# Rework of the Q/K preparation pipeline (PSUM placement, engine split, two-block lag) and simpler semaphores around the output and K buffers

A Trainium2 kernel in raw Bass, reviewed for correctness before it was run.

## The reference

~~~python
import numpy as np
import jax
import jax.numpy as jnp
def _softmax(x, axis=-1):
    return jax.nn.softmax(x, axis=axis)
def _gelu(x):
    return jax.nn.gelu(x, approximate=True)
def _silu(x):
    return jax.nn.silu(x)
def _sigmoid(x):
    return jax.nn.sigmoid(x)
def _layernorm(x, axis=-1, eps=1e-5):
    m = jnp.mean(x, axis=axis, keepdims=True)
    v = jnp.var(x, axis=axis, keepdims=True)
    return (x - m) / jnp.sqrt(v + eps)
def _scatter_add(tgt, idx, src, axis=0):
    return tgt.at[idx].add(src)
def _segment_sum(src, seg, n):
    return jax.ops.segment_sum(src, seg, n)
kernel_name = 'mk_adj_resnorm_d1_adj_256_a2fd0e'
def setup_inputs(seed: int = 0):
    np.random.seed(seed)
    _w = jnp.asarray
    def _rec_inputs():
        import jax
        import jax.numpy as jnp
        _gk = jax.random.key(seed)
        x = -0.0005207 + 1.001 * jax.random.normal(jax.random.fold_in(_gk, 1), (8192, 256), jnp.float32)
        _a = jax.random.bernoulli(jax.random.fold_in(_gk, 2), 0.000976562, (8192, 8192))
        _a = jnp.logical_or(_a, jnp.swapaxes(_a, -1, -2))
        _a = jnp.logical_or(_a, jnp.eye(8192, dtype=bool))
        adj = _a.astype(jnp.int32)
        return x, adj
    x, adj = _rec_inputs()
    def _L0_gnn_setup():
        import jax, jax.numpy as jnp
        import numpy as np
        N, D, H = (8192, 256, 128)
        KEEP_RATIO = 0.5
        TEMP = 1.0
        COS_EPS = 0.0001
        NEG = -9000000000000000.0
        def _cos_normalize(x):
            n = jnp.linalg.norm(x, axis=-1, keepdims=True)
            return x / jnp.maximum(n, COS_EPS)
        key = jax.random.key(seed)
        k1, k2, k3, k4 = jax.random.split(key, 4)
        features = jax.random.normal(k1, (N, D), dtype=jnp.float32)
        adj = jax.random.randint(k2, (N, N), 0, 2, dtype=jnp.int32)
        Wq = jax.random.normal(k3, (H, D), dtype=jnp.float32) * 0.001
        Wk = jax.random.normal(k4, (H, D), dtype=jnp.float32) * 0.001
        return {'features': features, 'adj': adj, 'Wq': Wq, 'Wk': Wk}
    _L0_gnn_all = _L0_gnn_setup()
    _L0_gnn_in = {k: v for k, v in _L0_gnn_all.items() if k in ('Wq', 'Wk', )}
    del _L0_gnn_all
    return {
        "x": x,
        "adj": adj,
        "L0_gnn_Wq": _L0_gnn_in["Wq"],
        "L0_gnn_Wk": _L0_gnn_in["Wk"],
    }
def reference(x, adj, L0_gnn_Wq, L0_gnn_Wk):
    import jax
    import jax.numpy as jnp
    def _L0_gnn_ref(features, adj, Wq, Wk):
        import jax, jax.numpy as jnp
        import numpy as np
        N, D, H = (8192, 256, 128)
        KEEP_RATIO = 0.5
        TEMP = 1.0
        COS_EPS = 0.0001
        NEG = -9000000000000000.0
        def _cos_normalize(x):
            n = jnp.linalg.norm(x, axis=-1, keepdims=True)
            return x / jnp.maximum(n, COS_EPS)
        Qn = _cos_normalize(features @ Wq.T)
        Kn = _cos_normalize(features @ Wk.T)
        raw_att = Kn @ Qn.T
        att = jnp.where(adj > 0, raw_att, NEG) * TEMP
        att = jax.nn.softmax(att, axis=1)
        prop_fea = att @ features
        adj_mask = (jnp.sum(adj, axis=1) > 0).astype(features.dtype)[:, None]
        prop_fea = adj_mask * prop_fea + (1.0 - adj_mask) * features
        return (1.0 - KEEP_RATIO) * prop_fea + KEEP_RATIO * features
    x = _layernorm(x + _L0_gnn_ref(x, adj, L0_gnn_Wq, L0_gnn_Wk), axis=-1)
    return x
_drawn_inputs = setup_inputs
def setup_inputs(seed=0):
    import zlib
    import numpy as np
    out = dict(_drawn_inputs(seed))
    spreads = {}
    factors = {}
    for name, (base, spread) in spreads.items():
        noise = np.random.default_rng([zlib.crc32(name.encode()), seed]).standard_normal(out[name].shape)
        drawn = base * np.exp(spread * noise) if base else spread * noise
        out[name] = jnp.asarray(drawn.astype(out[name].dtype))
    for name, factor in factors.items():
        out[name] = (out[name] * factor).astype(out[name].dtype)
    return out
~~~

## The kernel before

This version passed the check below.

~~~python
from contextlib import ExitStack
import concourse.bass as bass
from concourse import mybir
FP32, FP16 = mybir.dt.float32, mybir.dt.float16
INT32, INT8 = mybir.dt.int32, mybir.dt.int8
ALU, ACT, AX = mybir.AluOpType, mybir.ActivationFunctionType, mybir.AxisListType
def adjacency_attention(nc, x, adj, w_q, w_k, out):
    N, D = x.shape
    H = w_q.shape[0]
    P = 128
    QUADS, LANES = 4, 32
    TB = 4
    BLOCKS = N // (P * TB)
    ROWS = P * TB
    DH = D // P
    XW = D + 1
    STEP = 2
    STEPS = N // P // STEP
    CHUNK_STEPS = 4
    CHUNKS = STEPS // CHUNK_STEPS
    CW = N // QUADS // CHUNKS
    GROUPS = ROWS // LANES
    HALF = CW // 2
    TURN = 8
    LAG = 2
    EB = 4
    TOTAL = BLOCKS * STEPS
    SCALE = 16.0
    NORM_MIN_SQ = 1e-4 ** 2
    EPS = 1e-5
    LOAD = 16 * QUADS
    x_tiles = x.rearrange("(q b c t) d -> b q c (t d)", q=QUADS, b=BLOCKS, c=LANES, t=TB)
    out_tiles = out.rearrange("(q b c t) d -> b q c (t d)", q=QUADS, b=BLOCKS, c=LANES, t=TB)
    adj_tiles = adj.rearrange("(r b c t) (q x w) -> b x q c t r w",
                              r=QUADS, b=BLOCKS, c=LANES, t=TB, q=QUADS, x=CHUNKS, w=CW)
    k_store = nc.dram_tensor("k_split", (BLOCKS, P, 2 * ROWS), FP16, kind="Internal").ap()
    ctx = ExitStack()
    with ctx:
        def sb(name, shape, dt):
            return ctx.enter_context(nc.sbuf_tensor(name, shape, dt))
        def sem(name):
            return ctx.enter_context(nc.semaphore(name))
        xh = sb("xh", [P, N // P, XW], FP16)
        xl = sb("xl", [P, N // P, D], FP16)
        qh = sb("qh", [P, N], FP16)
        ql = sb("ql", [P, N], FP16)
        kk = sb("kk", [P, 2, 2 * ROWS], FP16)
        raw = [sb(f"raw{i}", [P, GROUPS, CW], INT32) for i in range(2)]
        packed = sb("packed", [P, 2, GROUPS, HALF], INT8)
        mask = sb("mask", [P, 2, ROWS, TB], INT8)
        ex = sb("ex", [P, EB, STEP * ROWS], FP32)
        ph = sb("ph", [P, EB, STEP * ROWS], FP16)
        pl = sb("pl", [P, EB, STEP * ROWS], FP16)
        acc_s = sb("acc_s", [P, TB, XW], FP32)
        x_row = sb("x_row", [P, TB, D], FP32)
        y = sb("y", [P, TB, D], FP32)
        ident = sb("ident", [P, P], FP32)
        minus_half = sb("minus_half", [P, 2 * TB], FP32)
        w_nat = sb("w_nat", [P, 2, D], FP32)
        w_t = sb("w_t", [P, DH, 2 * H], FP32)
        ss = sb("ss", [P, 2 * TB], FP32)
        ss_c = sb("ss_c", [P, 2 * TB], FP32)
        rn = sb("rn", [P, 2 * TB], FP32)
        half_m = sb("half_m", [P, TB], FP32)
        r_max = sb("r_max", [P, TB], FP32)
        r_inv = sb("r_inv", [P, TB], FP32)
        r_half = sb("r_half", [P, TB], FP32)
        x_fac = sb("x_fac", [P, TB], FP32)
        stats = sb("stats", [P, TB, 6], FP32)
        mean = sb("mean", [P, TB], FP32)
        diff = sb("diff", [P, TB], FP32)
        diff_sq = sb("diff_sq", [P, TB], FP32)
        var_sum = sb("var_sum", [P, TB], FP32)
        var_mean = sb("var_mean", [P, TB], FP32)
        var_e = sb("var_e", [P, TB], FP32)
        rstd = sb("rstd", [P, TB], FP32)
        xs = [x_row, y]
        xt = ex[:, 0, :]
        sq = ex[:, 1, :]
        qkn = ex[:, 2, :]
        k_split = [ph[:, i, :] for i in range(2)]
        acc = ctx.enter_context(nc.psum_tensor("acc", [P, TB, 512], FP32))
        sc = ctx.enter_context(nc.psum_tensor("sc", [P, 2, STEP, ROWS], FP32))
        xt_p = acc[:, 0:2, :].rearrange("p a (t d) -> p (a t) d", d=D)
        qk_p = acc[:, 2:4, :].rearrange("p a (t h) -> p (a t) h", h=2 * H)
        w_loaded, w_tr, w_ready = sem("w_loaded"), sem("w_tr"), sem("w_ready")
        const_set, ident_set = sem("const_set"), sem("ident_set")
        xs_loaded = [sem("xs_loaded0"), sem("xs_loaded1")]
        x_transposed, xt_copied, projected = sem("x_transposed"), sem("xt_copied"), sem("projected")
        squared, summed, clamped, rn_ready = sem("squared"), sem("summed"), sem("clamped"), sem("rn_ready")
        normed, qk_transposed, split_hi, split_lo = sem("normed"), sem("qk_transposed"), sem("split_hi"), sem("split_lo")
        x_hi, x_lo = sem("x_hi"), sem("x_lo")
        k_stored = [sem("k_stored0"), sem("k_stored1")]
        adj_loaded = [sem("adj_loaded0"), sem("adj_loaded1")]
        k_loaded = [sem("k_loaded0"), sem("k_loaded1")]
        k_next = sem("k_next")
        FIN = 5 + 3 * TB + 7
        adj_packed, mask_ready = sem("adj_packed"), sem("mask_ready")
        scores_ready, exp_done, masked = sem("scores_ready"), sem("exp_done"), sem("masked")
        hi_done, lo_done, av_done = sem("hi_done"), sem("lo_done"), sem("av_done")
        acc_ready, acc_copied = sem("acc_ready"), sem("acc_copied")
        x_loaded, fin, rstd_ready, y_done, stored = sem("x_loaded"), sem("fin"), sem("rstd_ready"), sem("y_done"), sem("stored")
        block = ctx.enter_context(nc.Block())
        def turns(eng, turn, last_apart=False):
            ends = STEPS - TURN if last_apart else STEPS
            turn(0, 0)
            with_loop(eng, TURN, STEPS, TURN, lambda m: turn(0, m))
            def whole(i):
                turn(i, 0)
                with_loop(eng, TURN, STEPS, TURN, lambda m: turn(i, m))
            with_loop(eng, 1, BLOCKS - 1, 1, whole)
            turn(BLOCKS - 1, 0)
            with_loop(eng, TURN, ends, TURN, lambda m: turn(BLOCKS - 1, m))
            if last_apart:
                turn(BLOCKS - 1, ends)
        def with_loop(eng, start, stop, by, body):
            with eng.Fori(start // by, stop // by) as i:
                body(i * by)
        def wait(eng, s, value):
            if not isinstance(value, int) or value > 0:
                eng.wait_ge(s, value)
        @block.sync
        def _(sp):
            sp.dma_start(w_nat[:, 0, :], w_q).then_inc(w_loaded, 16)
            sp.dma_start(w_nat[:, 1, :], w_k).then_inc(w_loaded, 16)
            def load_x(dst, b, s):
                for q in range(QUADS):
                    sp.dma_start(dst[LANES * q:LANES * (q + 1)].rearrange("p t d -> p (t d)"),
                                 x_tiles[b, q]).then_inc(s, 16)
            def load_adj(i, c, slot):
                for q in range(QUADS):
                    sp.dma_start(raw[slot][LANES * q:LANES * (q + 1)], adj_tiles[i, c, q])\
                      .then_inc(adj_loaded[slot], 16)
            for u in range(2):
                load_x(xs[u], u, xs_loaded[u])
            for c in range(2):
                load_adj(0, c, c)
            def pair(j):
                for u in range(2):
                    b = 2 * j + u
                    sp.wait_ge(x_transposed, b + 1)
                    sp.wait_ge(x_lo, b + 1)
                    load_x(xs[u], b + 2, xs_loaded[u])
                    sp.wait_ge(split_lo, b + 1)
                    sp.wait_ge(split_hi, b + 1)
                    sp.dma_start(k_store[b], k_split[u]).then_inc(k_stored[u], 16)
            with_loop(sp, 0, BLOCKS // 2 - 1, 1, pair)
            for u in range(2):
                b = BLOCKS - 2 + u
                sp.wait_ge(split_lo, b + 1)
                sp.wait_ge(split_hi, b + 1)
                sp.dma_start(k_store[b], k_split[u]).then_inc(k_stored[u], 16)
            for u in range(2):
                sp.wait_ge(k_stored[u], 16 * (BLOCKS // 2))
            for u in range(2):
                sp.dma_start(kk[:, u, :], k_store[u]).then_inc(k_loaded[u], 16)
            sp.wait_ge(x_lo, BLOCKS)
            load_x(x_row, 0, x_loaded)
            def loads(i, c0):
                for u in range(2):
                    c = CHUNKS * i + c0 + u
                    sp.wait_ge(adj_packed, CHUNK_STEPS * (c - 1))
                    load_adj(i, c0 + u, u)
            def store_block(i):
                for q in range(QUADS):
                    sp.dma_start(out_tiles[i, q], y[LANES * q:LANES * (q + 1)].rearrange("p t d -> p (t d)"))\
                      .then_inc(stored, 16)
            with_loop(sp, 2, CHUNKS, 2, lambda c: loads(0, c))
            def later_block(i, more_k=True):
                loads(i, 0)
                loads(i, 2)
                loads(i, 4)
                sp.wait_ge(y_done, TB * i)
                store_block(i - 1)
                load_x(x_row, i, x_loaded)
                if more_k:
                    sp.wait_ge(scores_ready, STEPS * i)
                    nxt = i + 1
                    par = nxt % 2
                    sp.dma_start(kk[:, bass.ds(par, 1), :].rearrange("p a n -> p (a n)"), k_store[nxt])\
                      .then_inc(k_next, 16)
                loads(i, 6)
            with_loop(sp, 1, BLOCKS - 1, 1, later_block)
            later_block(BLOCKS - 1, False)
            sp.wait_ge(y_done, TB * BLOCKS)
            store_block(BLOCKS - 1)
            sp.wait_ge(stored, LOAD * BLOCKS)
        @block.gpsimd
        def _(pool):
            nc.gpsimd.memset(ident[:], 0.0).then_inc(ident_set, 1)
            pool.wait_ge(ident_set, 1)
            nc.gpsimd.affine_select(out=ident[:], in_=ident[:], compare_op=ALU.not_equal, fill=1.0, base=0,
                                    pattern=[[-1, P]], channel_multiplier=1).then_inc(ident_set, 1)
            nc.gpsimd.memset(minus_half[:], -0.5).then_inc(const_set, 1)
            nc.gpsimd.memset(xh[:, :, D:XW], 1.0).then_inc(const_set, 1)
            pool.wait_ge(const_set, 2)
            def pair(j):
                for u in range(2):
                    b = 2 * j + u
                    pool.wait_ge(xs_loaded[u], LOAD * (j + 1))
                    nc.gpsimd.tensor_copy(xh[:, bass.ds(TB * b, TB), 0:D], xs[u][:]).then_inc(x_hi, 1)
                    pool.wait_ge(x_hi, b + 1)
                    nc.gpsimd.tensor_tensor(xl[:, bass.ds(TB * b, TB), :], xs[u][:],
                                            xh[:, bass.ds(TB * b, TB), 0:D], ALU.subtract).then_inc(x_lo, 1)
                    pool.wait_ge(clamped, b + 1)
                    nc.gpsimd.tensor_tensor(rn[:], ss_c[:], minus_half[:], ALU.pow).then_inc(rn_ready, 1)
            with_loop(pool, 0, BLOCKS // 2, 1, pair)
            def rows_std(i):
                pool.wait_ge(fin, FIN * (i + 1))
                nc.gpsimd.tensor_tensor(rstd[:], var_e[:], minus_half[:, 0:TB], ALU.pow).then_inc(rstd_ready, 1)
            with_loop(pool, 0, BLOCKS, 1, rows_std)
        @block.scalar
        def _(act):
            act.wait_ge(w_tr, 1)
            nc.scalar.copy(w_t[:], acc[:, 0, :].rearrange("p (h n) -> p h n", h=DH)).then_inc(w_ready, 1)
            def split(b, u):
                act.wait_ge(qk_transposed, b + 1)
                nc.scalar.copy(qh[:, bass.ds(ROWS * b, ROWS)], sc[:, u, 0, :])
                nc.scalar.copy(k_split[u][:, 0:ROWS], sc[:, u, 1, :]).then_inc(split_hi, 1)
            def prep(j, first=False):
                for u in range(2):
                    b = 2 * j + u
                    act.wait_ge(x_transposed, b + 1)
                    if not (first and u == 0):
                        act.wait_ge(projected, b)
                    nc.scalar.copy(xt, xt_p.rearrange("p t d -> p (t d)")).then_inc(xt_copied, 1)
                    if not (first and u == 0):
                        if not first:
                            act.wait_ge(k_stored[1 - u], 16 * (j - 1 + u))
                        split(b - 1, 1 - u)
                    act.wait_ge(projected, b + 1)
                    if not (first and u == 0):
                        act.wait_ge(summed, b)
                    nc.scalar.activation(sq, qk_p.rearrange("p t h -> p (t h)"), ACT.Square).then_inc(squared, 1)
            prep(0, True)
            with_loop(act, 1, BLOCKS // 2, 1, prep)
            act.wait_ge(k_stored[1], 16 * (BLOCKS // 2 - 1))
            split(BLOCKS - 1, 1)
            def pack(c, slot, p):
                half, part = p // 2, p % 2
                g = GROUPS // 2
                if part == 0:
                    wait(act, mask_ready, CHUNK_STEPS * (c - 1) + 2 * (half + 1))
                nc.scalar.activation(packed[:, half, g * part:g * (part + 1), :],
                                     raw[slot][:, g * part:g * (part + 1), HALF * half:HALF * (half + 1)],
                                     ACT.Sign).then_inc(adj_packed, 1)
            act.wait_ge(adj_loaded[0], LOAD)
            for p in range(4):
                pack(0, 0, p)
            act.wait_ge(split_lo, BLOCKS)
            for u in range(2):
                act.wait_ge(k_stored[u], 16 * (BLOCKS // 2))
            def high(n, slot):
                wait(act, av_done, n - EB + 1)
                act.wait_ge(masked, n + 1)
                nc.scalar.copy(ph[:, slot, :], ex[:, slot, :]).then_inc(hi_done, 1)
            def copy_acc(i):
                wait(act, y_done, TB * i)
                for t in range(TB):
                    if t < TB - 1:
                        act.wait_ge(acc_ready, (TB - 1) * i + t + 1)
                    else:
                        act.wait_ge(av_done, STEPS * (i + 1))
                    nc.scalar.copy(acc_s[:, t, :], acc[:, t, 0:XW]).then_inc(acc_copied, 1)
            def turn(i, m0):
                n0 = STEPS * i + m0
                for s in range(TURN):
                    n = n0 + s
                    act.wait_ge(scores_ready, n + 1)
                    wait(act, lo_done, n - EB + 1)
                    nc.scalar.activation(ex[:, s % EB, :], sc[:, s % 2].rearrange("p a n -> p (a n)"), ACT.Exp,
                                         scale=1.0 / SCALE ** 2).then_inc(exp_done, 1)
                    if not (isinstance(n, int) and n == 0):
                        high(n - 1, (s - 1) % EB)
                    last = isinstance(n, int) and n >= TOTAL - CHUNK_STEPS
                    if not last:
                        slot = 1 - s // CHUNK_STEPS
                        c = CHUNKS * i + _div(m0, CHUNK_STEPS) + s // CHUNK_STEPS + 1
                        if s % CHUNK_STEPS == 0:
                            act.wait_ge(adj_loaded[slot], (LOAD // TURN) * (n0 + (TURN if slot else 2 * TURN)))
                        pack(c, slot, s % CHUNK_STEPS)
                    if isinstance(m0, int) and m0 == 0 and s == LAG - 1 and not (isinstance(i, int) and i == 0):
                        copy_acc(i - 1)
            turns(act, turn, last_apart=True)
            high(TOTAL - 1, (TOTAL - 1) % EB)
            copy_acc(BLOCKS - 1)
        @block.vector
        def _(dve):
            def split(b, u):
                dve.wait_ge(split_hi, b + 1)
                nc.vector.tensor_tensor(ql[:, bass.ds(ROWS * b, ROWS)], sc[:, u, 0, :],
                                        qh[:, bass.ds(ROWS * b, ROWS)], ALU.subtract)
                nc.vector.tensor_tensor(k_split[u][:, ROWS:2 * ROWS], sc[:, u, 1, :], k_split[u][:, 0:ROWS],
                                        ALU.subtract).then_inc(split_lo, 1)
            def prep(j, first=False):
                for u in range(2):
                    b = 2 * j + u
                    dve.wait_ge(squared, b + 1)
                    if not (first and u == 0):
                        dve.wait_ge(rn_ready, b)
                    nc.vector.reduce_sum(ss[:], sq.rearrange("p (a h) -> p a h", h=H), AX.X).then_inc(summed, 1)
                    dve.wait_ge(summed, b + 1)
                    nc.vector.tensor_scalar(ss_c[:], ss[:], NORM_MIN_SQ, SCALE ** -2, ALU.max, ALU.mult)\
                      .then_inc(clamped, 1)
                    if not (first and u == 0):
                        split(b - 1, 1 - u)
                        dve.wait_ge(qk_transposed, b)
                    dve.wait_ge(rn_ready, b + 1)
                    nc.vector.tensor_tensor(qkn.rearrange("p (a h) -> p a h", h=H),
                                            qk_p.rearrange("p t (a h) -> p (t a) h", h=H),
                                            rn[:].unsqueeze(2).to_broadcast([P, 2 * TB, H]), ALU.mult)\
                      .then_inc(normed, 1)
            prep(0, True)
            with_loop(dve, 1, BLOCKS // 2, 1, prep)
            split(BLOCKS - 1, 1)
            def transpose_mask(c, half):
                dve.wait_ge(adj_packed, CHUNK_STEPS * c + 2 * (half + 1))
                wait(dve, masked, CHUNK_STEPS * (c - 1) + 2 * (half + 1))
                nc.vector.transpose(mask[:, half].rearrange("p r b -> p (r b)").bitcast(INT32),
                                    packed[:, half].rearrange("p g w -> p (g w)").bitcast(INT32))\
                  .then_inc(mask_ready, 2)
            def low(n, slot):
                dve.wait_ge(hi_done, n + 1)
                nc.vector.tensor_tensor(pl[:, slot, :], ex[:, slot, :], ph[:, slot, :], ALU.subtract)\
                  .then_inc(lo_done, 1)
            def chained(i, k):
                return FIN * i + k
            def row_factors(i):
                dve.wait_ge(acc_copied, TB * (i + 1))
                sums = acc_s[:, :, D]
                nc.vector.tensor_scalar(half_m[:], sums, 0.0, 0.5, ALU.is_gt, ALU.mult).then_inc(fin, 1)
                nc.vector.tensor_scalar(r_max[:], sums, 1e-30, None, ALU.max).then_inc(fin, 1)
                dve.wait_ge(fin, chained(i, 2))
                nc.vector.tensor_scalar(x_fac[:], half_m[:], -1.0, 2.0, ALU.mult, ALU.add).then_inc(fin, 1)
                nc.vector.reciprocal(r_inv[:], r_max[:]).then_inc(fin, 1)
                dve.wait_ge(fin, chained(i, 4))
                nc.vector.tensor_tensor(r_half[:], r_inv[:], half_m[:], ALU.mult).then_inc(fin, 1)
            def row_sums(i, t):
                k = 5 + 3 * t
                if t == 0:
                    dve.wait_ge(fin, chained(i, 5))
                    dve.wait_ge(x_loaded, LOAD * (i + 1))
                    wait(dve, stored, LOAD * i)
                nc.vector.tensor_scalar(y[:, t, :], x_row[:, t, :], x_fac[:, t:t + 1], None, ALU.mult)\
                  .then_inc(fin, 1)
                dve.wait_ge(fin, chained(i, k + 1))
                nc.vector.scalar_tensor_tensor(y[:, t, :], acc_s[:, t, 0:D], r_half[:, t:t + 1], y[:, t, :],
                                               ALU.mult, ALU.add).then_inc(fin, 1)
                dve.wait_ge(fin, chained(i, k + 2))
                nc.vector.bn_stats(stats[:, t, :], y[:, t, :]).then_inc(fin, 1)
            def row_moments(i):
                k = 5 + 3 * TB
                dve.wait_ge(fin, chained(i, k))
                nc.vector.tensor_tensor(mean[:], stats[:, :, 1], stats[:, :, 4], ALU.add).then_inc(fin, 1)
                nc.vector.tensor_tensor(diff[:], stats[:, :, 1], stats[:, :, 4], ALU.subtract).then_inc(fin, 1)
                nc.vector.tensor_tensor(var_sum[:], stats[:, :, 2], stats[:, :, 5], ALU.add).then_inc(fin, 1)
                dve.wait_ge(fin, chained(i, k + 3))
                nc.vector.scalar_tensor_tensor(diff_sq[:], diff[:], 0.25, diff[:], ALU.mult, ALU.mult).then_inc(fin, 1)
                nc.vector.tensor_scalar(var_mean[:], var_sum[:], 1.0 / D, EPS, ALU.mult, ALU.add).then_inc(fin, 1)
                nc.vector.tensor_scalar(mean[:], mean[:], 0.5, None, ALU.mult).then_inc(fin, 1)
                dve.wait_ge(fin, chained(i, k + 6))
                nc.vector.tensor_tensor(var_e[:], var_mean[:], diff_sq[:], ALU.add).then_inc(fin, 1)
            def row_norm(i, t):
                dve.wait_ge(rstd_ready, i + 1)
                nc.vector.tensor_scalar(y[:, t, :], y[:, t, :], mean[:, t:t + 1], rstd[:, t:t + 1],
                                        ALU.subtract, ALU.mult).then_inc(y_done, 1)
            transpose_mask(0, 0)
            def turn(i, m0):
                n0 = STEPS * i + m0
                for s in range(TURN):
                    n = n0 + s
                    c = CHUNKS * i + _div(m0, CHUNK_STEPS) + s // CHUNK_STEPS
                    q = s % CHUNK_STEPS
                    if q == 0:
                        transpose_mask(c, 1)
                    half, pair = q // 2, q % 2
                    dve.wait_ge(exp_done, n + 1)
                    dve.wait_ge(mask_ready, CHUNK_STEPS * c + 2 * (half + 1))
                    both = ex[:, s % EB, :].rearrange("p (a n) -> p a n", a=STEP)
                    nc.vector.scalar_tensor_tensor(
                        both, mask[:, half, :, STEP * pair:STEP * (pair + 1)].rearrange("p n a -> p a n"), 0.0,
                        both, ALU.is_gt, ALU.mult).then_inc(masked, 1)
                    if not (isinstance(n, int) and n == 0):
                        low(n - 1, (s - 1) % EB)
                    if q == CHUNK_STEPS - 1 and not (isinstance(n, int) and n == TOTAL - 1):
                        transpose_mask(c + 1, 0)
                    if isinstance(m0, int) and m0 == 0 and not (isinstance(i, int) and i == 0):
                        t = s - LAG - 1
                        if t == 0:
                            row_factors(i - 1)
                        if 0 <= t < TB:
                            row_sums(i - 1, t)
                        if t == TB - 1:
                            row_moments(i - 1)
                        if t == TB:
                            for tile in range(TB):
                                row_norm(i - 1, tile)
            turns(dve, turn, last_apart=True)
            low(TOTAL - 1, (TOTAL - 1) % EB)
            row_factors(BLOCKS - 1)
            for t in range(TB):
                row_sums(BLOCKS - 1, t)
            row_moments(BLOCKS - 1)
            for t in range(TB):
                row_norm(BLOCKS - 1, t)
        @block.tensor
        def _(pe):
            pe.wait_ge(ident_set, 2)
            pe.wait_ge(w_loaded, 32)
            for h in range(DH):
                for a in range(2):
                    last = nc.tensor.transpose(acc[:, 0, (2 * h + a) * H:(2 * h + a + 1) * H],
                                               w_nat[:, a, P * h:P * (h + 1)], ident[:])
            last.then_inc(w_tr, 1)
            pe.wait_ge(w_ready, 1)
            def transpose_qk(b, u):
                pe.wait_ge(normed, b + 1)
                for t in range(TB):
                    for a in range(2):
                        last = nc.tensor.transpose(sc[:, u, a, P * t:P * (t + 1)],
                                                   qkn[:, (2 * t + a) * H:(2 * t + a + 1) * H], ident[:])
                last.then_inc(qk_transposed, 1)
            def prep(j, first=False):
                for u in range(2):
                    b = 2 * j + u
                    pe.wait_ge(xs_loaded[u], LOAD * (j + 1))
                    if not (first and u == 0):
                        pe.wait_ge(xt_copied, b)
                    for t in range(TB):
                        for h in range(DH):
                            last = nc.tensor.transpose(xt_p[:, t, P * h:P * (h + 1)],
                                                       xs[u][:, t, P * h:P * (h + 1)], ident[:])
                    last.then_inc(x_transposed, 1)
                    if not (first and u == 0):
                        if not first:
                            pe.wait_ge(split_lo, b - 2)
                        transpose_qk(b - 1, 1 - u)
                    pe.wait_ge(xt_copied, b + 1)
                    for t in range(TB):
                        for h in range(DH):
                            last = nc.tensor.matmul(qk_p[:, t, :], xt[:, t * D + P * h:t * D + P * (h + 1)],
                                                    w_t[:, h, :], start=(h == 0), stop=(h == DH - 1))
                    last.then_inc(projected, 1)
            prep(0, True)
            with_loop(pe, 1, BLOCKS // 2, 1, prep)
            pe.wait_ge(split_lo, BLOCKS - 2)
            transpose_qk(BLOCKS - 1, 1)
            pe.wait_ge(split_lo, BLOCKS)
            pe.wait_ge(x_lo, BLOCKS)
            def scores(n, m0, s, k_off):
                wait(pe, exp_done, n - 1)
                for u in range(STEP):
                    at = P * (STEP * m0 + STEP * s + u)
                    q_hi, q_lo = qh[:, bass.ds(at, P)], ql[:, bass.ds(at, P)]
                    k_hi, k_lo = kk2[:, bass.ds(k_off, ROWS)], kk2[:, bass.ds(k_off + ROWS, ROWS)]
                    place = sc[:, s % 2, u, :]
                    nc.tensor.matmul(place, q_hi, k_hi, start=True, stop=False)
                    nc.tensor.matmul(place, q_hi, k_lo, start=False, stop=False)
                    last = nc.tensor.matmul(place, q_lo, k_hi, start=False, stop=True)
                last.then_inc(scores_ready, 1)
            kk2 = kk[:].rearrange("p a n -> p (a n)")
            def weighted(n, tile0, slot, first, last_step, i=None):
                pe.wait_ge(hi_done, n + 1)
                pe.wait_ge(lo_done, n + 1)
                for t in range(TB):
                    if first and not (isinstance(i, int) and i == 0):
                        pe.wait_ge(acc_copied, TB * (i - 1) + t + 1)
                    for u in range(STEP):
                        xh_u = xh[:, bass.ds(tile0 + u, 1), :].rearrange("p a d -> p (a d)")
                        xl_u = xl[:, bass.ds(tile0 + u, 1), :].rearrange("p a d -> p (a d)")
                        cols = slice(u * ROWS + P * t, u * ROWS + P * (t + 1))
                        nc.tensor.matmul(acc[:, t, 0:XW], ph[:, slot, cols], xh_u,
                                         start=(first and u == 0), stop=False)
                        nc.tensor.matmul(acc[:, t, 0:D], ph[:, slot, cols], xl_u, start=False, stop=False)
                        last = nc.tensor.matmul(acc[:, t, 0:XW], pl[:, slot, cols], xh_u, start=False,
                                                stop=(last_step and u == STEP - 1))
                    if last_step and t < TB - 1:
                        last.then_inc(acc_ready, 1)
                last.then_inc(av_done, 1)
            def turn(i, m0):
                n0 = STEPS * i + m0
                block_start = isinstance(m0, int) and m0 == 0
                if block_start:
                    if isinstance(i, int) and i == 0:
                        pe.wait_ge(k_loaded[0], 16)
                    elif isinstance(i, int) and i == 1:
                        pe.wait_ge(k_loaded[1], 16)
                    else:
                        wait(pe, k_next, 16 * (i - 1))
                k_off = 2 * ROWS * (i % 2)
                for s in range(TURN):
                    scores(n0 + s, m0, s, k_off)
                    if block_start:
                        m = (s - LAG) % STEPS
                        if isinstance(i, int) and i == 0 and s < LAG:
                            continue
                        weighted(n0 + s - LAG, STEP * m, (s - LAG) % EB, m == 0, m == STEPS - 1, i)
                    else:
                        weighted(n0 + s - LAG, STEP * m0 + STEP * (s - LAG), (s - LAG) % EB, False, False)
            turns(pe, turn)
            for n in range(TOTAL - LAG, TOTAL):
                weighted(n, STEP * (n % STEPS), n % EB, False, n == TOTAL - 1)
def _div(v, d):
    return v // d if isinstance(v, int) else v >> (d.bit_length() - 1)
def kernel(x, adj, L0_gnn_Wq, L0_gnn_Wk):
    import numpy as _np
    import concourse.bacc as _bacc
    from concourse import mybir as _mybir
    from concourse.bass_utils import run_bass_kernel_spmd as _run
    nc = _bacc.Bacc("TRN2", target_bir_lowering=False, num_devices=1)
    arrays, args = {}, []
    for name, a in (("x", x), ("adj", adj), ("w_q", L0_gnn_Wq), ("w_k", L0_gnn_Wk)):
        a = _np.ascontiguousarray(a)
        arrays[name] = a
        args.append(nc.dram_tensor(name, a.shape, _mybir.dt.from_np(a.dtype), kind="ExternalInput").ap())
    args.append(nc.dram_tensor("out", arrays["x"].shape, _mybir.dt.float32, kind="ExternalOutput").ap())
    adjacency_attention(nc, *args)
    r = _run(nc, [arrays], core_ids=[0])
    return r.results[0]["out"]
~~~

## The change

The preparation phase is pipelined more deeply. Projections alternate between two PSUM places, transposed Q/K get a place of their own, and the transpose, split and store of a block run two blocks behind its projection. The fp16 high part of x moves from GpSimd to ScalarE, while GpSimd keeps the power and the low part. `k_loaded`/`k_next` are merged into a uniform count, `stored` becomes `y_free` with an initial credit, and the `y_done` wait in `copy_acc` is dropped as implied by other waits.

~~~diff
--- before.py
+++ after.py
@@ -27,8 +27,9 @@
     TOTAL = BLOCKS * STEPS
     SCALE = 16.0
     NORM_MIN_SQ = 1e-4 ** 2
     EPS = 1e-5
+    XL_POOL = True
     LOAD = 16 * QUADS
     x_tiles = x.rearrange("(q b c t) d -> b q c (t d)", q=QUADS, b=BLOCKS, c=LANES, t=TB)
     out_tiles = out.rearrange("(q b c t) d -> b q c (t d)", q=QUADS, b=BLOCKS, c=LANES, t=TB)
     adj_tiles = adj.rearrange("(r b c t) (q x w) -> b x q c t r w",
@@ -81,9 +82,10 @@
         k_split = [ph[:, i, :] for i in range(2)]
         acc = ctx.enter_context(nc.psum_tensor("acc", [P, TB, 512], FP32))
         sc = ctx.enter_context(nc.psum_tensor("sc", [P, 2, STEP, ROWS], FP32))
         xt_p = acc[:, 0:2, :].rearrange("p a (t d) -> p (a t) d", d=D)
-        qk_p = acc[:, 2:4, :].rearrange("p a (t h) -> p (a t) h", h=2 * H)
+        qk_p = [place.rearrange("p a (t h) -> p (a t) h", h=2 * H) for place in (acc[:, 2:4, :], sc[:, 1])]
+        qk_t = sc[:, 0]
         w_loaded, w_tr, w_ready = sem("w_loaded"), sem("w_tr"), sem("w_ready")
         const_set, ident_set = sem("const_set"), sem("ident_set")
         xs_loaded = [sem("xs_loaded0"), sem("xs_loaded1")]
         x_transposed, xt_copied, projected = sem("x_transposed"), sem("xt_copied"), sem("projected")
@@ -91,16 +93,16 @@
         normed, qk_transposed, split_hi, split_lo = sem("normed"), sem("qk_transposed"), sem("split_hi"), sem("split_lo")
         x_hi, x_lo = sem("x_hi"), sem("x_lo")
         k_stored = [sem("k_stored0"), sem("k_stored1")]
         adj_loaded = [sem("adj_loaded0"), sem("adj_loaded1")]
-        k_loaded = [sem("k_loaded0"), sem("k_loaded1")]
+        k_loaded = sem("k_loaded")
         k_next = sem("k_next")
         FIN = 5 + 3 * TB + 7
         adj_packed, mask_ready = sem("adj_packed"), sem("mask_ready")
         scores_ready, exp_done, masked = sem("scores_ready"), sem("exp_done"), sem("masked")
         hi_done, lo_done, av_done = sem("hi_done"), sem("lo_done"), sem("av_done")
         acc_ready, acc_copied = sem("acc_ready"), sem("acc_copied")
-        x_loaded, fin, rstd_ready, y_done, stored = sem("x_loaded"), sem("fin"), sem("rstd_ready"), sem("y_done"), sem("stored")
+        x_loaded, fin, rstd_ready, y_done, y_free = sem("x_loaded"), sem("fin"), sem("rstd_ready"), sem("y_done"), sem("y_free")
         block = ctx.enter_context(nc.Block())
         def turns(eng, turn, last_apart=False):
             ends = STEPS - TURN if last_apart else STEPS
             turn(0, 0)
@@ -118,8 +120,12 @@
                 body(i * by)
         def wait(eng, s, value):
             if not isinstance(value, int) or value > 0:
                 eng.wait_ge(s, value)
+        def x_low(on, eng, b, u):
+            eng.wait_ge(x_hi, b + 1)
+            on.tensor_tensor(xl[:, bass.ds(TB * b, TB), :], xs[u][:], xh[:, bass.ds(TB * b, TB), 0:D],
+                             ALU.subtract).then_inc(x_lo, 1)
         @block.sync
         def _(sp):
             sp.dma_start(w_nat[:, 0, :], w_q).then_inc(w_loaded, 16)
             sp.dma_start(w_nat[:, 1, :], w_k).then_inc(w_loaded, 16)
@@ -134,27 +140,27 @@
             for u in range(2):
                 load_x(xs[u], u, xs_loaded[u])
             for c in range(2):
                 load_adj(0, c, c)
+            def store_k(b, u):
+                sp.wait_ge(split_lo, b + 1)
+                sp.dma_start(k_store[b], k_split[u]).then_inc(k_stored[u], 16)
             def pair(j):
                 for u in range(2):
                     b = 2 * j + u
                     sp.wait_ge(x_transposed, b + 1)
                     sp.wait_ge(x_lo, b + 1)
                     load_x(xs[u], b + 2, xs_loaded[u])
-                    sp.wait_ge(split_lo, b + 1)
-                    sp.wait_ge(split_hi, b + 1)
-                    sp.dma_start(k_store[b], k_split[u]).then_inc(k_stored[u], 16)
-            with_loop(sp, 0, BLOCKS // 2 - 1, 1, pair)
-            for u in range(2):
-                b = BLOCKS - 2 + u
-                sp.wait_ge(split_lo, b + 1)
-                sp.wait_ge(split_hi, b + 1)
-                sp.dma_start(k_store[b], k_split[u]).then_inc(k_stored[u], 16)
+                    if not (isinstance(b, int) and b < 2):
+                        store_k(b - 2, u)
+            pair(0)
+            with_loop(sp, 1, BLOCKS // 2 - 1, 1, pair)
+            for b in range(BLOCKS - 4, BLOCKS):
+                store_k(b, b % 2)
             for u in range(2):
                 sp.wait_ge(k_stored[u], 16 * (BLOCKS // 2))
             for u in range(2):
-                sp.dma_start(kk[:, u, :], k_store[u]).then_inc(k_loaded[u], 16)
+                sp.dma_start(kk[:, u, :], k_store[u]).then_inc(k_loaded if u == 0 else k_next, 16)
             sp.wait_ge(x_lo, BLOCKS)
             load_x(x_row, 0, x_loaded)
             def loads(i, c0):
                 for u in range(2):
@@ -163,9 +169,9 @@
                     load_adj(i, c0 + u, u)
             def store_block(i):
                 for q in range(QUADS):
                     sp.dma_start(out_tiles[i, q], y[LANES * q:LANES * (q + 1)].rearrange("p t d -> p (t d)"))\
-                      .then_inc(stored, 16)
+                      .then_inc(y_free, 16)
             with_loop(sp, 2, CHUNKS, 2, lambda c: loads(0, c))
             def later_block(i, more_k=True):
                 loads(i, 0)
                 loads(i, 2)
@@ -183,28 +189,26 @@
             with_loop(sp, 1, BLOCKS - 1, 1, later_block)
             later_block(BLOCKS - 1, False)
             sp.wait_ge(y_done, TB * BLOCKS)
             store_block(BLOCKS - 1)
-            sp.wait_ge(stored, LOAD * BLOCKS)
+            sp.wait_ge(y_free, LOAD * (BLOCKS + 1))
         @block.gpsimd
         def _(pool):
             nc.gpsimd.memset(ident[:], 0.0).then_inc(ident_set, 1)
             pool.wait_ge(ident_set, 1)
             nc.gpsimd.affine_select(out=ident[:], in_=ident[:], compare_op=ALU.not_equal, fill=1.0, base=0,
                                     pattern=[[-1, P]], channel_multiplier=1).then_inc(ident_set, 1)
             nc.gpsimd.memset(minus_half[:], -0.5).then_inc(const_set, 1)
+            nc.gpsimd.memset(half_m[:], 0.0).then_inc(y_free, LOAD)
             nc.gpsimd.memset(xh[:, :, D:XW], 1.0).then_inc(const_set, 1)
             pool.wait_ge(const_set, 2)
             def pair(j):
                 for u in range(2):
                     b = 2 * j + u
-                    pool.wait_ge(xs_loaded[u], LOAD * (j + 1))
-                    nc.gpsimd.tensor_copy(xh[:, bass.ds(TB * b, TB), 0:D], xs[u][:]).then_inc(x_hi, 1)
-                    pool.wait_ge(x_hi, b + 1)
-                    nc.gpsimd.tensor_tensor(xl[:, bass.ds(TB * b, TB), :], xs[u][:],
-                                            xh[:, bass.ds(TB * b, TB), 0:D], ALU.subtract).then_inc(x_lo, 1)
                     pool.wait_ge(clamped, b + 1)
                     nc.gpsimd.tensor_tensor(rn[:], ss_c[:], minus_half[:], ALU.pow).then_inc(rn_ready, 1)
+                    if XL_POOL:
+                        x_low(nc.gpsimd, pool, b, u)
             with_loop(pool, 0, BLOCKS // 2, 1, pair)
             def rows_std(i):
                 pool.wait_ge(fin, FIN * (i + 1))
                 nc.gpsimd.tensor_tensor(rstd[:], var_e[:], minus_half[:, 0:TB], ALU.pow).then_inc(rstd_ready, 1)
@@ -213,29 +217,29 @@
         def _(act):
             act.wait_ge(w_tr, 1)
             nc.scalar.copy(w_t[:], acc[:, 0, :].rearrange("p (h n) -> p h n", h=DH)).then_inc(w_ready, 1)
             def split(b, u):
+                wait(act, k_stored[u], _pairs(b) * 16)
                 act.wait_ge(qk_transposed, b + 1)
-                nc.scalar.copy(qh[:, bass.ds(ROWS * b, ROWS)], sc[:, u, 0, :])
-                nc.scalar.copy(k_split[u][:, 0:ROWS], sc[:, u, 1, :]).then_inc(split_hi, 1)
-            def prep(j, first=False):
+                nc.scalar.copy(qh[:, bass.ds(ROWS * b, ROWS)], qk_t[:, 0, :])
+                nc.scalar.copy(k_split[u][:, 0:ROWS], qk_t[:, 1, :]).then_inc(split_hi, 1)
+            def prep(j):
                 for u in range(2):
                     b = 2 * j + u
                     act.wait_ge(x_transposed, b + 1)
-                    if not (first and u == 0):
-                        act.wait_ge(projected, b)
+                    wait(act, projected, b)
                     nc.scalar.copy(xt, xt_p.rearrange("p t d -> p (t d)")).then_inc(xt_copied, 1)
-                    if not (first and u == 0):
-                        if not first:
-                            act.wait_ge(k_stored[1 - u], 16 * (j - 1 + u))
-                        split(b - 1, 1 - u)
+                    act.wait_ge(xs_loaded[u], LOAD * (j + 1))
+                    nc.scalar.copy(xh[:, bass.ds(TB * b, TB), 0:D], xs[u][:]).then_inc(x_hi, 1)
+                    if not (isinstance(b, int) and b < 2):
+                        split(b - 2, u)
                     act.wait_ge(projected, b + 1)
-                    if not (first and u == 0):
-                        act.wait_ge(summed, b)
-                    nc.scalar.activation(sq, qk_p.rearrange("p t h -> p (t h)"), ACT.Square).then_inc(squared, 1)
-            prep(0, True)
-            with_loop(act, 1, BLOCKS // 2, 1, prep)
-            act.wait_ge(k_stored[1], 16 * (BLOCKS // 2 - 1))
+                    wait(act, summed, b)
+                    nc.scalar.activation(sq, qk_p[u].rearrange("p t h -> p (t h)"), ACT.Square).then_inc(squared, 1)
+            prep(0)
+            prep(1)
+            with_loop(act, 2, BLOCKS // 2, 1, prep)
+            split(BLOCKS - 2, 0)
             split(BLOCKS - 1, 1)
             def pack(c, slot, p):
                 half, part = p // 2, p % 2
                 g = GROUPS // 2
@@ -254,9 +258,8 @@
                 wait(act, av_done, n - EB + 1)
                 act.wait_ge(masked, n + 1)
                 nc.scalar.copy(ph[:, slot, :], ex[:, slot, :]).then_inc(hi_done, 1)
             def copy_acc(i):
-                wait(act, y_done, TB * i)
                 for t in range(TB):
                     if t < TB - 1:
                         act.wait_ge(acc_ready, (TB - 1) * i + t + 1)
                     else:
@@ -287,32 +290,34 @@
         @block.vector
         def _(dve):
             def split(b, u):
                 dve.wait_ge(split_hi, b + 1)
-                nc.vector.tensor_tensor(ql[:, bass.ds(ROWS * b, ROWS)], sc[:, u, 0, :],
+                nc.vector.tensor_tensor(ql[:, bass.ds(ROWS * b, ROWS)], qk_t[:, 0, :],
                                         qh[:, bass.ds(ROWS * b, ROWS)], ALU.subtract)
-                nc.vector.tensor_tensor(k_split[u][:, ROWS:2 * ROWS], sc[:, u, 1, :], k_split[u][:, 0:ROWS],
+                nc.vector.tensor_tensor(k_split[u][:, ROWS:2 * ROWS], qk_t[:, 1, :], k_split[u][:, 0:ROWS],
                                         ALU.subtract).then_inc(split_lo, 1)
-            def prep(j, first=False):
+            def prep(j):
                 for u in range(2):
                     b = 2 * j + u
+                    if not XL_POOL:
+                        x_low(nc.vector, dve, b, u)
+                    if not (isinstance(b, int) and b < 2):
+                        split(b - 2, u)
                     dve.wait_ge(squared, b + 1)
-                    if not (first and u == 0):
-                        dve.wait_ge(rn_ready, b)
                     nc.vector.reduce_sum(ss[:], sq.rearrange("p (a h) -> p a h", h=H), AX.X).then_inc(summed, 1)
                     dve.wait_ge(summed, b + 1)
+                    wait(dve, rn_ready, b)
                     nc.vector.tensor_scalar(ss_c[:], ss[:], NORM_MIN_SQ, SCALE ** -2, ALU.max, ALU.mult)\
                       .then_inc(clamped, 1)
-                    if not (first and u == 0):
-                        split(b - 1, 1 - u)
-                        dve.wait_ge(qk_transposed, b)
+                    wait(dve, qk_transposed, b)
                     dve.wait_ge(rn_ready, b + 1)
                     nc.vector.tensor_tensor(qkn.rearrange("p (a h) -> p a h", h=H),
-                                            qk_p.rearrange("p t (a h) -> p (t a) h", h=H),
+                                            qk_p[u].rearrange("p t (a h) -> p (t a) h", h=H),
                                             rn[:].unsqueeze(2).to_broadcast([P, 2 * TB, H]), ALU.mult)\
                       .then_inc(normed, 1)
-            prep(0, True)
+            prep(0)
             with_loop(dve, 1, BLOCKS // 2, 1, prep)
+            split(BLOCKS - 2, 0)
             split(BLOCKS - 1, 1)
             def transpose_mask(c, half):
                 dve.wait_ge(adj_packed, CHUNK_STEPS * c + 2 * (half + 1))
                 wait(dve, masked, CHUNK_STEPS * (c - 1) + 2 * (half + 1))
@@ -339,9 +344,9 @@
                 k = 5 + 3 * t
                 if t == 0:
                     dve.wait_ge(fin, chained(i, 5))
                     dve.wait_ge(x_loaded, LOAD * (i + 1))
-                    wait(dve, stored, LOAD * i)
+                    dve.wait_ge(y_free, LOAD * (i + 1))
                 nc.vector.tensor_scalar(y[:, t, :], x_row[:, t, :], x_fac[:, t:t + 1], None, ALU.mult)\
                   .then_inc(fin, 1)
                 dve.wait_ge(fin, chained(i, k + 1))
                 nc.vector.scalar_tensor_tensor(y[:, t, :], acc_s[:, t, 0:D], r_half[:, t:t + 1], y[:, t, :],
@@ -412,40 +417,38 @@
                     last = nc.tensor.transpose(acc[:, 0, (2 * h + a) * H:(2 * h + a + 1) * H],
                                                w_nat[:, a, P * h:P * (h + 1)], ident[:])
             last.then_inc(w_tr, 1)
             pe.wait_ge(w_ready, 1)
-            def transpose_qk(b, u):
+            def transpose_qk(b):
                 pe.wait_ge(normed, b + 1)
+                wait(pe, split_lo, b)
                 for t in range(TB):
                     for a in range(2):
-                        last = nc.tensor.transpose(sc[:, u, a, P * t:P * (t + 1)],
+                        last = nc.tensor.transpose(qk_t[:, a, P * t:P * (t + 1)],
                                                    qkn[:, (2 * t + a) * H:(2 * t + a + 1) * H], ident[:])
                 last.then_inc(qk_transposed, 1)
-            def prep(j, first=False):
+            def prep(j):
                 for u in range(2):
                     b = 2 * j + u
                     pe.wait_ge(xs_loaded[u], LOAD * (j + 1))
-                    if not (first and u == 0):
-                        pe.wait_ge(xt_copied, b)
+                    wait(pe, xt_copied, b)
                     for t in range(TB):
                         for h in range(DH):
                             last = nc.tensor.transpose(xt_p[:, t, P * h:P * (h + 1)],
                                                        xs[u][:, t, P * h:P * (h + 1)], ident[:])
                     last.then_inc(x_transposed, 1)
-                    if not (first and u == 0):
-                        if not first:
-                            pe.wait_ge(split_lo, b - 2)
-                        transpose_qk(b - 1, 1 - u)
+                    if not (isinstance(b, int) and b < 2):
+                        transpose_qk(b - 2)
                     pe.wait_ge(xt_copied, b + 1)
                     for t in range(TB):
                         for h in range(DH):
-                            last = nc.tensor.matmul(qk_p[:, t, :], xt[:, t * D + P * h:t * D + P * (h + 1)],
+                            last = nc.tensor.matmul(qk_p[u][:, t, :], xt[:, t * D + P * h:t * D + P * (h + 1)],
                                                     w_t[:, h, :], start=(h == 0), stop=(h == DH - 1))
                     last.then_inc(projected, 1)
-            prep(0, True)
+            prep(0)
             with_loop(pe, 1, BLOCKS // 2, 1, prep)
-            pe.wait_ge(split_lo, BLOCKS - 2)
-            transpose_qk(BLOCKS - 1, 1)
+            transpose_qk(BLOCKS - 2)
+            transpose_qk(BLOCKS - 1)
             pe.wait_ge(split_lo, BLOCKS)
             pe.wait_ge(x_lo, BLOCKS)
             def scores(n, m0, s, k_off):
                 wait(pe, exp_done, n - 1)
@@ -481,13 +484,11 @@
                 n0 = STEPS * i + m0
                 block_start = isinstance(m0, int) and m0 == 0
                 if block_start:
                     if isinstance(i, int) and i == 0:
-                        pe.wait_ge(k_loaded[0], 16)
-                    elif isinstance(i, int) and i == 1:
-                        pe.wait_ge(k_loaded[1], 16)
+                        pe.wait_ge(k_loaded, 16)
                     else:
-                        wait(pe, k_next, 16 * (i - 1))
+                        pe.wait_ge(k_next, 16 * i)
                 k_off = 2 * ROWS * (i % 2)
                 for s in range(TURN):
                     scores(n0 + s, m0, s, k_off)
                     if block_start:
@@ -499,8 +500,10 @@
                         weighted(n0 + s - LAG, STEP * m0 + STEP * (s - LAG), (s - LAG) % EB, False, False)
             turns(pe, turn)
             for n in range(TOTAL - LAG, TOTAL):
                 weighted(n, STEP * (n % STEPS), n % EB, False, n == TOTAL - 1)
+def _pairs(b):
+    return b // 2 if isinstance(b, int) else b >> 1
 def _div(v, d):
     return v // d if isinstance(v, int) else v >> (d.bit_length() - 1)
 def kernel(x, adj, L0_gnn_Wq, L0_gnn_Wk):
     import numpy as _np
~~~

## The check

The check is the build for the chip, then a run in the instruction-level simulator with its race detector on. The run must end, and the outputs must be finite and agree with the reference within bounds. The ways it can end:

A. it passes
B. a data race: two accesses to the same memory (SBUF, PSUM or DRAM) that nothing orders, a PSUM bank conflict among them
C. a semaphore race: a wait that different increments can meet, or an increment or clear that is not ordered with a wait and can change what the wait sees
D. deadlock or hang: instructions wait on each other for ever, whether the build finds the cycle, the simulator stops, or the run times out
E. NaN or inf turns up in an output or on the way
F. wrong values: finite, but they differ from the reference by more than the check allows
G. a read of memory that was never written or still holds another tile's data, or an access out of bounds
H. the build refuses the kernel: no space, an operand or instruction that the hardware rules do not allow, or a check of the builder such as low-precision accumulation
I. the chip stops the program with an error

## The review, before the run

**PSUM in preparation.** `xt_p` is banks 0-1, `qk_p[0]` banks 2-3, `qk_t` banks 4-5 and `qk_p[1]` banks 6-7.
- `qk_p[u]`: block b overwrites block b-2. PE first runs `transpose_qk(b - 2)`, whose `pe.wait_ge(normed, b + 1)` means normed ≥ b-1 here. ScalarE's Square precedes that through `squared`.
- `qk_t`: `wait(pe, split_lo, b)` covers both readers, because VectorE's split waits `split_hi`.
- The Trainium skill's "PSUM — Partial Sum Buffer" counts two engines reading one bank at once as a collision. ScalarE and VectorE reads of each place are chained by `squared` or `split_hi`, so none overlap.
- Before the main loop PE has waited normed 16, split_lo 16 and x_lo 16, so `sc` and `acc` are free.

**SBUF in preparation.**
- `xt` is guarded by `projected` ≥ b, `sq` by `summed` ≥ b and `qkn` by `qk_transposed` ≥ b.
- `ss`, `ss_c`: the `rn_ready` wait now follows `reduce_sum`. The previous trip already ended with `rn_ready, b + 1`, so the old readers are done.
- `xs[u]` reload: `x_transposed` covers PE. `x_lo` covers GpSimd and, through `x_hi`, ScalarE. GpSimd no longer waits on `xs_loaded`, but `x_hi` carries that order.
- `k_split[u]`: `wait(act, k_stored[u], _pairs(b) * 16)`. For split block 2m+u this is 16·m, exactly the stores of earlier blocks of that parity.
- Dropping SP's `split_hi` wait is safe, since `split_lo` follows it.

**Trip counts.**
- PE and VectorE: blocks 0..13 in the loop, then 14 and 15.
- ScalarE: 0,1 in `prep(1)`, 2..13 in the loop, then 14 and 15.
- SP: 0..11 in the loop, then 12..15.

**Deadlock.** VectorE trip b waits `qk_transposed` ≥ b, which PE produces in trip b+1. That needs normed ≥ b (VectorE trip b-1), split_lo ≥ b-1 (head of VectorE trip b) and x block b+1. The load of b+1 needs x_lo for b-1, hence clamped for b-1, which is earlier. At the tail, transpose 14 needs split 13, normed 15 needs transpose 14, transpose 15 needs split 14, and split 14 needs store 12. No cycle appears.

**`k_next`.** The initial load gives 16 and fourteen later loads reach 240. Block 15 waits 16·15 = 240. The load for block i+1 follows `y_done` ≥ 4i, which comes from inside block i, so it cannot satisfy PE's wait for block i.

**`y_free`.** GpSimd adds 64 once and each `store_block` adds 64. Row block i waits 64(i+1), and the end waits 64·17 = 1088. Store 0 follows VectorE's first wait through `y_done`, so each wait has one possible set of increments. Mixing engine and DMA increments departs from the advice to dedicate a semaphore in the Trainium skill's "DMA: Bandwidth & Descriptors", but the sums hold. An engine increment above 1 already passed with `mask_ready`.

**`half_m`.** The GpSimd memset and VectorE's write in `row_factors(0)` come before VectorE's `y_free` wait. They are ordered by GpSimd's in-order completion followed by `rn_ready`.

**`acc_s` without the `y_done` wait.** `copy_acc(i)` runs after `high(n - 1)` at step 1 of block i+1, which waits masked ≥ 32(i+1)+1. VectorE issues that masking after `row_sums(i-1)` at steps 3-6 of block i. The final copy waits masked ≥ TOTAL. The write-after-read is covered.

**Least trusted place.** `memset(xh[:, :, D:XW], 1.0)` on GpSimd is not ordered with ScalarE's first two copies into `xh[..., 0:D]`. Rows are 257 wide: the memset touches only element 256 and the copies only 0..255. The bytes are disjoint, so only a detector using bounding ranges would object. From block 2 on, the reload after `x_lo` orders them. PE's full-row reads follow `x_lo` ≥ 16, after `const_set`.

**Numerics.** The hi/lo split is the same and the low part is taken from the stored high part. All `qh`, `ql`, `xh` and `xl` slices are written.

Chances: A 0.74, B 0.11, C 0.04, D 0.03, E 0.01, F 0.03, G 0.01, H 0.02, I 0.01.

Forecast: A

## The result

The version passed the check.

## Why

The run passed build, simulator and race detector. It does not report which orderings mattered, so the reasons below come from the code. Every slip named is not run.

**One transposed place.** `qk_t` (`sc[:, 0]`) now serves all blocks. `transpose_qk(b)` holds PE with `wait(pe, split_lo, b)`, so block b-1's split is finished. VectorE's split follows `split_hi`, so that wait covers ScalarE's reads too. Without it, PE could write two banks still being read.

**Two projection places.** Block b writes `qk_p[u]`, last used by block b-2. Before projecting, PE runs `transpose_qk(b - 2)`, whose normed wait has the value b-1. That counts VectorE's last read of block b-2, and the Square came earlier through `squared`. Projecting ahead of that call would remove the order.

**Shared row buffer.** ScalarE, PE and GpSimd all read `xs[u]`. The reload waits `x_transposed` and `x_lo`. GpSimd's `x_low` waits `x_hi`, so `x_lo` also covers ScalarE's copy.

**K staging.** `split` waits `wait(act, k_stored[u], _pairs(b) * 16)`. For block 14 that is 7·16 = 112, the stores of blocks 0, 2, …, 12. Asking for one more store would wait for block 14's own store, which needs that split: a deadlock.

**Lag and trip counts.** PE transposes blocks 0..13 in the loop and 14, 15 after it; VectorE splits the same way. ScalarE splits 0 and 1 in `prep(1)`, 2..13 in its loop, and 14, 15 last. SP stores 0..11 in its loop and 12..15 after it. VectorE's trip b waits for transpose b-1, which PE issues in trip b+1. The load for that trip needs `x_lo` of block b-1, hence `clamped` from VectorE's trip b-1. PE's trip b+1 also waits for split b-2, which stands at the head of VectorE's trip b, before that wait. These chains lead back to earlier points of VectorE's program, so they form no cycle.

**`y_free`.** The memset gives 64 and each of 16 stores gives 4·16 = 64, so the final wait of 64·17 = 1088 is met. Store 0 follows `y_done`, which follows VectorE's wait for 64, so DMA increments cannot meet that wait.

**`k_next`.** One load gives 16, and 14 later loads bring it to 240, which is 16·15 for block 15. The load for block i+1 follows `y_done` of 4i. VectorE produces that inside block i, after PE's wait there.

**Dropped `y_done` wait.** `copy_acc(i)` in a later block comes after a `high` that waits `masked` ≥ 32(i+1)+1. VectorE issues that masking after its reads of `acc_s` for block i-1, at steps 3 to 6 of block i. The last `copy_acc` follows `masked` ≥ `TOTAL`.

**Numerics.** `x_low` subtracts the stored `xh`, so the low part corrects the rounding of ScalarE's copy, up to its own rounding to fp16.

**Not settled.** ScalarE's copies for blocks 0 and 1 have no wait on GpSimd's `memset(xh[:, :, D:XW], 1.0)`. The bytes are disjoint, column 256 against 0..255, and the detector raised nothing. The run does not show how it compares accesses, nor whether the rework is faster.

## On a chip

The Trainium skill's "DMA: Bandwidth & Descriptors" asks for a dedicated semaphore that is 0 at its first DMA use, and the skill's key constraints give 1 as the increment of a compute semaphore. By the code, `y_free` already holds 64 from a single increment of a GpSimd memset when the first store adds to it, and the simulator accepted this. No chip run is shown, so whether the credit is harmless there, and how the engines' timing plays out, stays open.

## The review in hindsight

The forecast was right. What decided it was closing each removed wait with another one. `y_done` in `copy_acc` was replaced by the `masked` chain, GpSimd's `xs_loaded` by `x_hi`, and SP's `split_hi` by `split_lo`. Adding up `k_next` to 240 and `y_free` to 1088 closed the counting faults.

Naming the `xh` memset as the least trusted place was fair: no wait orders that pair for the first two blocks, and disjoint columns were the right argument.

Two points were thin. On `y_free` the review cited only the advice to dedicate a semaphore; the same rule also asks for zero at the first DMA use, which the initial 64 breaks. This did not affect the simulator. On `half_m` it said "GpSimd's in-order completion" without quoting the instruction it works through: GpSimd's power `tensor_tensor`, which increments `rn_ready` and is issued behind the `half_m` memset. `rn_ready` does not count the `half_m` memset itself, so the order does rest on in-order completion.

## What to carry to other kernels

When a change drops a wait, find the remaining chain of waits that implies it and check its value at the first and last trip. When a pipeline gains a block of lag, count for each engine which blocks fall in the prologue, the loop and the tail, and follow each chain of waits, also where it passes through another engine's later trip, to check that it leads back to an earlier point of the waiting engine's own program. When an engine's increment is used as an initial credit on a DMA semaphore, check that no DMA increment can meet the first wait, and note that the skill asks for such a semaphore to be dedicated and zero at first DMA use.
